# Ordering of the q and k transposes, the score matmuls and the own-key matmuls in the TensorE attention step

A Trainium2 kernel in raw Bass, reviewed for correctness before it was run.

## The reference

~~~python
import numpy as np
import jax
import jax.numpy as jnp
def _softmax(x, axis=-1):
    return jax.nn.softmax(x, axis=axis)
def _gelu(x):
    return jax.nn.gelu(x, approximate=True)
def _silu(x):
    return jax.nn.silu(x)
def _sigmoid(x):
    return jax.nn.sigmoid(x)
def _layernorm(x, axis=-1, eps=1e-05):
    m = jnp.mean(x, axis=axis, keepdims=True)
    v = jnp.var(x, axis=axis, keepdims=True)
    return (x - m) / jnp.sqrt(v + eps)
def _scatter_add(tgt, idx, src, axis=0):
    return tgt.at[idx].add(src)
def _segment_sum(src, seg, n):
    return jax.ops.segment_sum(src, seg, n)
kernel_name = 'mk_seq_postln_d1_jaxref_r4_9938ad'
def setup_inputs(seed: int=0):
    np.random.seed(seed)
    _w = jnp.asarray
    def _L0_attn_setup():
        import jax, jax.numpy as jnp
        import numpy as np
        DIM = 256
        HEADS = 16
        HEAD_DIM = DIM // HEADS
        SCALE = float(HEAD_DIM ** (-0.25))
        ROPE_BASE = 10000.0
        def apply_rope(x):
            B, N, H, D = x.shape
            half = D // 2
            inv_freq = 1.0 / ROPE_BASE ** (jnp.arange(half, dtype=jnp.float32) / half)
            freqs = jnp.arange(N, dtype=jnp.float32)[:, None] * inv_freq[None, :]
            cos = jnp.cos(freqs)[None, :, None, :].astype(x.dtype)
            sin = jnp.sin(freqs)[None, :, None, :].astype(x.dtype)
            x1, x2 = (x[..., :half], x[..., half:])
            return jnp.concatenate([x1 * cos - x2 * sin, x1 * sin + x2 * cos], axis=-1)
        key = jax.random.key(seed)
        k1, k2, k3 = jax.random.split(key, 3)
        x = jax.random.normal(k1, (4, 1024, DIM), dtype=jnp.float32)
        w_qkv = jax.random.normal(k2, (DIM, 3 * DIM), dtype=jnp.float32) * 0.02
        w_out = jax.random.normal(k3, (DIM, DIM), dtype=jnp.float32) * 0.02
        return {'x': x, 'w_qkv': w_qkv, 'w_out': w_out}
    _L0_attn_in = _L0_attn_setup()
    def _L0_ffn_setup():
        import jax, jax.numpy as jnp
        import numpy as np
        TOP_K = 32
        TEMPERATURE = 1.0
        PARAM_SCALE = 0.02
        def _compose_weight(logits, A, B):
            vals, idx = jax.lax.top_k(logits, TOP_K)
            w = jax.nn.softmax(vals / TEMPERATURE)
            A_sel = A[idx]
            B_sel = B[idx]
            return jnp.einsum('k,kir,kro->io', w, A_sel, B_sel)
        key = jax.random.key(seed)
        ks = jax.random.split(key, 7)
        B, S, D, F, P, R = (2, 256, 256, 1024, 64, 64)
        x = jax.random.normal(ks[0], (B, S, D), dtype=jnp.float32)
        fc1_A = jax.random.normal(ks[1], (P, D, R), dtype=jnp.float32) * PARAM_SCALE
        fc1_B = jax.random.normal(ks[2], (P, R, F), dtype=jnp.float32) * PARAM_SCALE
        fc2_A = jax.random.normal(ks[3], (P, F, R), dtype=jnp.float32) * PARAM_SCALE
        fc2_B = jax.random.normal(ks[4], (P, R, D), dtype=jnp.float32) * PARAM_SCALE
        fc1_logits = jax.random.normal(ks[5], (P,), dtype=jnp.float32)
        fc2_logits = jax.random.normal(ks[6], (P,), dtype=jnp.float32)
        return {'x': x, 'fc1_A': fc1_A, 'fc1_B': fc1_B, 'fc2_A': fc2_A, 'fc2_B': fc2_B, 'fc1_logits': fc1_logits, 'fc2_logits': fc2_logits}
    _L0_ffn_in = _L0_ffn_setup()
    _d = {'L0_attn_x': _L0_attn_in['x'], 'L0_attn_w_qkv': _L0_attn_in['w_qkv'], 'L0_attn_w_out': _L0_attn_in['w_out'], 'L0_ffn_fc1_A': _L0_ffn_in['fc1_A'], 'L0_ffn_fc1_B': _L0_ffn_in['fc1_B'], 'L0_ffn_fc2_A': _L0_ffn_in['fc2_A'], 'L0_ffn_fc2_B': _L0_ffn_in['fc2_B'], 'L0_ffn_fc1_logits': _L0_ffn_in['fc1_logits'], 'L0_ffn_fc2_logits': _L0_ffn_in['fc2_logits']}
    _x0 = _d['L0_attn_x']
    _d['L0_attn_x'] = jax.random.normal(jax.random.fold_in(jax.random.key(seed), 1), (8, 1024, 256), dtype=_x0.dtype)
    del _x0
    return _d
def reference(L0_attn_x, L0_attn_w_qkv, L0_attn_w_out, L0_ffn_fc1_A, L0_ffn_fc1_B, L0_ffn_fc2_A, L0_ffn_fc2_B, L0_ffn_fc1_logits, L0_ffn_fc2_logits):
    def _L0_attn_ref(x, w_qkv, w_out):
        import jax, jax.numpy as jnp
        import numpy as np
        DIM = 256
        HEADS = 16
        HEAD_DIM = DIM // HEADS
        SCALE = float(HEAD_DIM ** (-0.25))
        ROPE_BASE = 10000.0
        def apply_rope(x):
            B, N, H, D = x.shape
            half = D // 2
            inv_freq = 1.0 / ROPE_BASE ** (jnp.arange(half, dtype=jnp.float32) / half)
            freqs = jnp.arange(N, dtype=jnp.float32)[:, None] * inv_freq[None, :]
            cos = jnp.cos(freqs)[None, :, None, :].astype(x.dtype)
            sin = jnp.sin(freqs)[None, :, None, :].astype(x.dtype)
            x1, x2 = (x[..., :half], x[..., half:])
            return jnp.concatenate([x1 * cos - x2 * sin, x1 * sin + x2 * cos], axis=-1)
        B, N, D = x.shape
        qkv = x @ w_qkv
        q, k, v = jnp.split(qkv, 3, axis=-1)
        q = q.reshape(B, N, HEADS, HEAD_DIM)
        k = k.reshape(B, N, HEADS, HEAD_DIM)
        v = v.reshape(B, N, HEADS, HEAD_DIM)
        q = apply_rope(q)
        k = apply_rope(k)
        q = jax.nn.elu(q * SCALE) + 1.0
        k = jax.nn.elu(k * SCALE) + 1.0
        qT = jnp.moveaxis(q, 1, 0)
        kT = jnp.moveaxis(k, 1, 0)
        vT = jnp.moveaxis(v, 1, 0)
        kv0 = jnp.zeros((B, HEADS, HEAD_DIM, HEAD_DIM), dtype=q.dtype)
        ks0 = jnp.zeros((B, HEADS, HEAD_DIM), dtype=q.dtype)
        def step(carry, qkv_t):
            kv, ks = carry
            qt, kt, vt = qkv_t
            kv = kv + jnp.einsum('bhd,bhm->bhdm', kt, vt)
            ks = ks + kt
            denom = jnp.maximum(jnp.einsum('bhd,bhd->bh', qt, ks), 1e-06)
            out_t = jnp.einsum('bhd,bhdm->bhm', qt, kv) / denom[..., None]
            return ((kv, ks), out_t)
        _, outT = jax.lax.scan(step, (kv0, ks0), (qT, kT, vT))
        out = jnp.moveaxis(outT, 0, 1).reshape(B, N, D)
        return out @ w_out
    def _L0_ffn_ref(x, fc1_A, fc1_B, fc2_A, fc2_B, fc1_logits, fc2_logits):
        import jax, jax.numpy as jnp
        import numpy as np
        TOP_K = 32
        TEMPERATURE = 1.0
        PARAM_SCALE = 0.02
        def _compose_weight(logits, A, B):
            vals, idx = jax.lax.top_k(logits, TOP_K)
            w = jax.nn.softmax(vals / TEMPERATURE)
            A_sel = A[idx]
            B_sel = B[idx]
            return jnp.einsum('k,kir,kro->io', w, A_sel, B_sel)
        W1 = _compose_weight(fc1_logits, fc1_A, fc1_B)
        W2 = _compose_weight(fc2_logits, fc2_A, fc2_B)
        h = jax.nn.gelu(jnp.einsum('bsd,df->bsf', x, W1))
        return jnp.einsum('bsf,fd->bsd', h, W2)
    x = L0_attn_x
    x = _layernorm(x + _L0_attn_ref(x, L0_attn_w_qkv, L0_attn_w_out), axis=-1)
    x = _layernorm(x + _L0_ffn_ref(x, L0_ffn_fc1_A, L0_ffn_fc1_B, L0_ffn_fc2_A, L0_ffn_fc2_B, L0_ffn_fc1_logits, L0_ffn_fc2_logits), axis=-1)
    return x
_drawn_inputs = setup_inputs
def setup_inputs(seed=0):
    import zlib
    import numpy as np
    out = dict(_drawn_inputs(seed))
    spreads = {}
    factors = {'L0_attn_w_qkv': 6.397,
     'L0_attn_w_out': 6.432,
     'L0_ffn_fc1_A': 8.0,
     'L0_ffn_fc1_B': 8.0,
     'L0_ffn_fc2_A': 8.0,
     'L0_ffn_fc2_B': 8.0,
     'L0_ffn_fc1_logits': 8.0,
     'L0_ffn_fc2_logits': 8.0}
    for name, (base, spread) in spreads.items():
        noise = np.random.default_rng([zlib.crc32(name.encode()), seed]).standard_normal(out[name].shape)
        drawn = base * np.exp(spread * noise) if base else spread * noise
        out[name] = jnp.asarray(drawn.astype(out[name].dtype))
    for name, factor in factors.items():
        out[name] = (out[name] * factor).astype(out[name].dtype)
    return out
~~~

## The kernel before

This version failed with a data race:

~~~text
PsumBankConflict: PSUM bank conflict (core 0): PE WRITE(psum) and the earlier Activation READ(psum) both use PSUM bank 7, partitions 0-31, and nothing orders them: the earlier instruction is Activation instruction #17 and engine PE is only synchronized with Activation instructions through #16. Two engines may not access one 2048-byte PSUM bank within the same 32-partition quadrant at the same time, reads included and whether or not their bytes overlap (here partitions 0-127 on Activation and 0-63 on PE): the bank is one single-ported RAM per partition and the hardware does not arbitrate. On trn2 the NEFF runs to completion and NRT reports TRAINIUM_NC_ERROR_TYPE_PSUM_COLLISION (NRT_EXEC_COMPLETED_WITH_ERR, code 1004), a colliding read can return corrupted data and a colliding Activation or DVE write is mostly dropped; measured for every pairing of a PE write, an Activation read or write and a DVE read or write in one block, clean across quadrants and across banks. Order the two with a semaphore wait, or put them on different banks. (neuron-cc's scheduler fences such pairs, in a pass concourse does not run; Tile serializes the accesses to each PSUM bank.)
Prior Instruction I-894 : ACT Activation out=[dt.float32@qT_set:[[256, 128], [1, 256]]] in=[dt.float32@psum_set+3584:[[4096, 128], [1, 256]], 0, 1, 0] func=ActivationFunctionType.Copy  update:S[qT_ready]++1
[cut]
~~~

Parts that the change does not touch are left out, as marked.

~~~python
from contextlib import ExitStack
import concourse.bass as bass
from concourse import mybir
F32 = mybir.dt.float32
F32R = mybir.dt.float32r
U32 = mybir.dt.uint32
ALU = mybir.AluOpType
ACT = mybir.ActivationFunctionType
AX = mybir.AxisListType
P = 128
BATCH, SEQ, DIM = 8, 1024, 256
HEADS, HD = 16, 16
HALF = 64
TILES = BATCH * SEQ // P
TILES_PER_SEQ = SEQ // P
KT = DIM // P
FFN = 1024
PRIMS, TOPK, RANK = 64, 32, 64
PAIRS = TOPK // 2
SLOTS = 4
ROUNDS = PAIRS // SLOTS
GROUP = 4
GROUPS = TILES // GROUP
FB = FFN // P
RING = 4
SPLITS = 2
LN_EPS = 1e-5
DEN_MIN = 1e-6
NEG = -3.0e38
CONSTS = dict(tri=P, tri_rest=P, score_mask=HALF, head_mask=P, ident=P, even=1, odd=1)
# ... lines 31 to 36 left out
def build_program(nc, xT, x, w_qkv, w_out, consts, rope_table, logits, factors, out):
    with ExitStack() as ctx:
        def sb(name, shape, dt=F32):
            return ctx.enter_context(nc.sbuf_tensor(name, shape, dt))
        def sem(name):
            return ctx.enter_context(nc.semaphore(name))
        psum = ctx.enter_context(nc.psum_tensor("psum", [P, 8, 512], F32))
# ... lines 44 to 64 left out
        rope_cos, rope_sin, roped, feat_exp, feat_relu = (scratch[:, i] for i in range(5))
        feat = sb("feat", [P, 2, 2 * DIM])
        v_pad = sb("v_pad", [P, 2, HEADS, 2 * HD])
        den_prod = sb("den_prod", [P, DIM])
# ... lines 69 to 109 left out
        b_scores = psum[:, 4:8, :]
        b_kT, b_qT = bank[6][:, 0:DIM], bank[7][:, 0:DIM]
        def flat(a):
            return a.rearrange("p a d -> p (a d)")
# ... lines 114 to 122 left out
        (x_high, x_low, qk_ready, v_ready, qk_used, v_used, roped_ready, exp_done, relu_done, feat_ready,
         carry_ready, ksum_ready, ksum_used, den_done, den_max_done, den_inv_done, qnorm_ready,
         state_ready, mid_ready, own_done, kT_psum, qT_psum, kT_ready, qT_ready, scores_ready,
         scores_masked, o_ready, o_high, o_used, o_low, y_ready, y_used, stats1_ready) = (sem(n) for n in (
             "x_high", "x_low", "qk_ready", "v_ready", "qk_used", "v_used", "roped_ready", "exp_done", "relu_done",
             "feat_ready", "carry_ready", "ksum_ready", "ksum_used", "den_done", "den_max_done", "den_inv_done",
             "qnorm_ready", "state_ready", "mid_ready", "own_done", "kT_psum", "qT_psum",
             "kT_ready", "qT_ready", "scores_ready", "scores_masked", "o_ready", "o_high", "o_used", "o_low",
             "y_ready", "y_used", "stats1_ready"))
        (factor_high, factor_low, pair_summed, moment_step, w1_high, w1_low, w2_high, w2_low, var1_ready,
# ... lines 133 to 148 left out
        def at(t, least):
            return t >= least if isinstance(t, int) else least <= 1
        def before(t, end):
            return t < end if isinstance(t, int) else True
        def group_loop(engine, step):
            step(0, True, True)
# ... lines 155 to 158 left out
        def starts_late(g):
            return not isinstance(g, int) or g > 0
        @block.sync
        def _(sp):
# ... lines 163 to 176 left out
            def gather(fc, n, s, first):
                if not first:
                    sp.wait_ge(factor_low, fc * PAIRS + n - SLOTS + 1)
                for half in range(2):
# ... lines 181 to 219 left out
        def _(pool):
# ... lines 221 to 229 left out
            def split_o(n):
# ... lines 231 to 233 left out
                nc.gpsimd.tensor_tensor(oT_low, oT[:], oT_high.bitcast(F32), ALU.subtract).then_inc(o_low, 1)
            def step(t, parity, number):
                if before(t, TILES - 1):
                    rope_sum(t + 1)
                if at(t, 1):
                    split_o(t - 1)
                if before(t, TILES - 3):
                    split_x(t + 3, 1 - parity)
            nc.gpsimd.memset(v_pad[:], 0.0).then_inc(zeroed, 1)
            nc.gpsimd.memset(exponent[:], -0.5).then_inc(zeroed, 1)
# ... lines 244 to 256 left out
        def _(act):
            copy = nc.scalar.activation
            def split_x(n, p, loads):
                act.wait_ge(s_xin[p], 16 * loads)
                if not (isinstance(n, int) and n < 2):
                    act.wait_ge(v_ready, n - 1)
                copy(xT_high[:, p], xT_in[:, p], ACT.Copy).then_inc(x_high, 1)
            def move_v(n, p):
                act.wait_ge(v_ready, n + 1)
                if isinstance(n, int) and n < 2:
                    act.wait_ge(zeroed, 2)
                dst = v_pad[:, p].rearrange("k (a b) c -> k a (b c)", b=2)
# ... lines 269 to 276 left out
            def move_o(n):
# ... lines 278 to 282 left out
                copy(oT[:], o, ACT.Copy).then_inc(o_used, 1)
            def step(t, parity, number):
                act.wait_ge(kT_psum, t + 1)
                copy(kT[:], b_kT.rearrange("p (k n) -> p k n", k=KT), ACT.Copy).then_inc(kT_ready, 1)
                if at(t, 1):
                    move_o(t - 1)
                if before(t, TILES - 1):
                    features(t + 1)
                    move_v(t + 1, 1 - parity)
                act.wait_ge(qT_psum, t + 1)
                q = b_qT.rearrange("p (k n) -> p k n", k=KT)
                copy(qT_heads[:, :, 0, :], q, ACT.Copy, scale=const("even")).then_inc(qT_ready, 1)
                copy(qT_heads[:, :, 1, :], q, ACT.Copy, scale=const("odd")).then_inc(qT_ready, 1)
                copy(qT[:], q, ACT.Copy).then_inc(qT_ready, 1)
                if before(t, TILES - 3):
                    split_x(t + 3, 1 - parity, number + 2 if parity == 1 else number + 1)
            split_x(0, 0, 1)
            for k in range(KT):
# ... lines 301 to 317 left out
            def split_factors(fc, n, s):
                act.wait_ge(s_slot[s], 32 * (fc * ROUNDS + n + 1))
                pair = fc * PAIRS + n * SLOTS + s
                if not (isinstance(n, int) and fc == 0 and n == 0 and s < SPLITS):
                    act.wait_ge(pair_summed, pair - SPLITS + 1)
                copy(factor_hl[:, 0, s % SPLITS, DIM:], slot[:, s, DIM:], ACT.Copy)
# ... lines 324 to 346 left out
            def group_step(g, has_next, has_third):
                for f in range(FB):
                    act.wait_ge(h_psum, g * FB + f + 1)
                    if f == 0 and starts_late(g):
                        act.wait_ge(y2_psum, g * GROUP)
                    copy(hT_hl[:, 0, f, :], bank[f % RING], ACT.Gelu_apprx_tanh)
# ... lines 353 to 359 left out
        def _(dve):
# ... lines 361 to 371 left out
            for r in range(TOPK // 8):
# ... lines 373 to 375 left out
                if r < TOPK // 8 - 1:
                    chained(nc.vector.match_replace(logit_sb[:], top_val[:, eight], logit_sb[:], NEG))
            nc.vector.tensor_scalar(neg_max[:], top_val[:, 0:1], -1.0, None, ALU.mult).then_inc(topk_done, 1)
            for k in range(KT):
                dve.wait_ge(w_high, k + 1)
# ... lines 381 to 398 left out
            def finish_features(n, p):
                dve.wait_ge(exp_done, n + 1)
                dve.wait_ge(relu_done, n + 1)
                nc.vector.scalar_tensor_tensor(out=feat[:, p, :], in0=feat_exp, scalar=1.0, in1=feat_relu,
                                               op0=ALU.min, op1=ALU.add).then_inc(feat_ready, 1)
            def mask_state(which):
# ... lines 405 to 407 left out
            def carry(t, new_sequence):
                if new_sequence is True:
                    nc.vector.memset(b_acc, 0.0).then_inc(topk_step, 1)
                    dve.wait_ge(topk_step, steps[0] + 1)
                elif new_sequence is not None:
                    with dve.If_eq(dve.to_reg(new_sequence % (TILES_PER_SEQ // 2)), 0):
                        dve.wait_ge(own_done, t)
                        nc.vector.memset(b_acc, 0.0)
                        nc.vector.drain()
                if at(t, 1):
                    dve.wait_ge(own_done, t)
                mask_state(0).then_inc(carry_ready, 1)
            def fence(semaphore, value):
                dve.wait_ge(semaphore, value)
                nc.vector.tensor_copy(fence_out[:], const("even"))
            def moments(stats, n, base, mean, var, signal):
# ... lines 424 to 427 left out
                dve.wait_ge(moment_step, base + 1)
                v.tensor_scalar(mean[:], moment_sum[:, 0:n], 0.5, None, ALU.mult)
                v.tensor_tensor(moment_sq[:, 0:n], moment_dif[:, 0:n], moment_dif[:, 0:n], ALU.mult)
                v.tensor_scalar(moment_var[:, 0:n], moment_m2[:, 0:n], 1.0 / DIM, LN_EPS, ALU.mult, ALU.add)\
                    .then_inc(moment_step, 1)
                dve.wait_ge(moment_step, base + 2)
                v.scalar_tensor_tensor(out=var[:], in0=moment_sq[:, 0:n], scalar=0.25, in1=moment_var[:, 0:n],
                                       op0=ALU.mult, op1=ALU.add).then_inc(signal, 1)
            def layer_norm1(n, p, loads):
                dve.wait_ge(s_res[p], 16 * loads)
                dve.wait_ge(y_ready, n + 1)
                row = flat(stream[:, bass.ds(n, 1), :])
                nc.vector.tensor_tensor(row, b_y[:, 0:DIM], row, ALU.add).then_inc(y_used, 1)
                fence(y_used, n + 1)
                nc.vector.bn_stats(flat(stats1[:, bass.ds(n, 1), :]), row).then_inc(stats1_ready, 1)
            def step(t, parity, number):
                if isinstance(t, int):
                    carry(t, True if t == 0 else None)
                else:
                    carry(t, number - 1 if parity == 0 else None)
                dve.wait_ge(ksum_ready, t + 1)
                nc.vector.tensor_tensor(den_prod[:], feat[:, parity, 0:DIM], b_ksum, ALU.mult).then_inc(ksum_used, 1)
                dve.wait_ge(ksum_used, t + 1)
                nc.vector.tensor_reduce(den[:], den_prod[:].rearrange("p (h c) -> p h c", c=HD), AX.X, ALU.add)\
                    .then_inc(den_done, 1)
                dve.wait_ge(den_done, t + 1)
                nc.vector.tensor_scalar(den_max[:], den[:], DEN_MIN, None, ALU.max).then_inc(den_max_done, 1)
                dve.wait_ge(den_max_done, t + 1)
                nc.vector.reciprocal(den_inv[:], den_max[:]).then_inc(den_inv_done, 1)
                dve.wait_ge(den_inv_done, t + 1)
                nc.vector.tensor_tensor(q_norm[:].rearrange("p (h c) -> p h c", c=HD),
                                        feat[:, parity, 0:DIM].rearrange("p (h c) -> p h c", c=HD),
                                        den_inv[:].unsqueeze(2).broadcast_to([P, HEADS, HD]), ALU.mult).then_inc(qnorm_ready, 1)
                if before(t, TILES - 1):
                    finish_features(t + 1, 1 - parity)
                if at(t, 1):
                    layer_norm1(t - 1, 1 - parity, number if parity == 1 else number - 1)
                dve.wait_ge(state_ready, 2 * t + 1)
                mask_state(1).then_inc(mid_ready, 1)
                for part in range(2):
                    dve.wait_ge(scores_ready, 2 * t + part + 1)
                    tiles = slice(2 * part, 2 * part + 2)
                    nc.vector.tensor_tensor(
                        scores_sb[:, tiles], b_scores[:, tiles, 0:4 * HALF].rearrange("p r (h q) -> p r h q", h=4),
                        const("score_mask").unsqueeze(1).unsqueeze(1).broadcast_to([P, 2, 4, HALF]),
                        ALU.mult).then_inc(scores_masked, 1)
                if before(t, TILES - 2):
                    rope(t + 2)
            rope(0)
            dve.wait_ge(w_high, KT + 1)
            nc.vector.tensor_tensor(wout_hl[:, 1].rearrange("p k n -> p (k n)"), raw_out,
                                    wout_hl[:, 0].rearrange("p k n -> p (k n)").bitcast(F32), ALU.subtract).then_inc(w_low, 1)
            dve.wait_ge(top_exp_done, 1)
            chained(nc.vector.reciprocal(top_inv[:], top_sum[:]))
            chained(nc.vector.tensor_scalar(top_scaled[:], top_exp[:], top_inv[:, 0:1], None, ALU.mult))
            for fc in range(2):
                last = nc.vector.tensor_scalar(top_w[:, fc, :], top_scaled[:], const("ident")[0:2, fc:fc + 1], None, ALU.mult)
            last.then_inc(top_w_done, 1)
            finish_features(0, 0)
            dve.wait_ge(bcast_ready, 1)
            nc.vector.tensor_copy(factor_w[:], b_y[:, DIM:DIM + 2 * PAIRS].rearrange("p (f n) -> p f n", f=2))\
                .then_inc(factor_w_ready, 1)
            rope(1)
            tile_loop(dve, step)
            def split_factors(fc, n, s):
                pair = fc * PAIRS + n * SLOTS + s
                dve.wait_ge(s_slot[s], 32 * (fc * ROUNDS + n + 1))
                dve.wait_ge(factor_high, pair + 1)
                high, low = factor_hl[:, 0, s % SPLITS], factor_hl[:, 1, s % SPLITS]
                nc.vector.tensor_tensor(low[:, DIM:], slot[:, s, DIM:], high[:, DIM:].bitcast(F32), ALU.subtract)
                nc.vector.scalar_tensor_tensor(out=low[:, 0:DIM], in0=slot[:, s, 0:DIM],
                                               scalar=factor_w[:, fc, bass.ds(n * SLOTS + s, 1)],
                                               in1=high[:, 0:DIM].bitcast(F32), op0=ALU.mult,
                                               op1=ALU.subtract).then_inc(factor_low, 1)
            def normalise1(g):
                for j in range(GROUP):
                    t = g * GROUP + j
                    row = flat(stream[:, bass.ds(t, 1), :])
                    nc.vector.tensor_scalar(row, row, mean1[:, bass.ds(t, 1)],
                                            rstd1[:, bass.ds(t, 1)], ALU.subtract, ALU.mult).then_inc(x1_ready, 1)
            def split_x1T(g, first_bank):
                for k in range(KT):
                    dve.wait_ge(x1T_high, 2 * g + k + 1)
                    nc.vector.tensor_tensor(x1T_hl[:, 1, k, :], bank[first_bank + k], x1T_hl[:, 0, k, :].bitcast(F32),
                                            ALU.subtract).then_inc(x1T_low, 1)
            for s in range(SLOTS):
                split_factors(0, 0, s)
                if s == SPLITS - 1:
                    layer_norm1(TILES - 1, 1, TILES // 2)
                    dve.wait_ge(stats1_ready, TILES)
                    moments(stats1, TILES, 0, mean1, var1, var1_ready)
            with dve.Fori(1, ROUNDS) as n:
                for s in range(SLOTS):
                    split_factors(0, n, s)
            for s in range(SLOTS):
                split_factors(1, 0, s)
                dve.wait_ge(w1_high, s + 1)
                part = slice(s % 2 * 512, (s % 2 + 1) * 512)
                nc.vector.tensor_tensor(w1_hl[:, 1, s // 2, part], bank[s], w1_hl[:, 0, s // 2, part].bitcast(F32),
                                        ALU.subtract).then_inc(w1_low, 1)
                if s == 0:
                    dve.wait_ge(rstd1_ready, 1)
                    normalise1(0)
            split_x1T(0, 0)
            with dve.Fori(1, ROUNDS) as n:
                for s in range(SLOTS):
                    split_factors(1, n, s)
            for k in range(2):
                dve.wait_ge(w2_high, k + 1)
                high, low = (w2_hl[:, i, 4 * k:4 * k + 4, :].rearrange("p (c f) n -> p c (f n)", c=2) for i in range(2))
                nc.vector.tensor_tensor(low, psum[:, 4 + 2 * k:6 + 2 * k, :], high.bitcast(F32),
                                        ALU.subtract).then_inc(w2_low, 1)
            def finish_group(g):
                dve.wait_ge(rstd2_ready, g + 1)
                for j in range(GROUP):
                    row = flat(stream[:, bass.ds(g * GROUP + j, 1), :])
                    last = nc.vector.tensor_scalar(row, row, mean2[:, j:j + 1], rstd2[:, j:j + 1], ALU.subtract, ALU.mult)
                last.then_inc(result_ready, 1)
            def group_step(g, has_next, has_third):
                for f in range(FB):
                    if f == 2 and starts_late(g):
                        finish_group(g - 1)
                    dve.wait_ge(h_act, g * FB + f + 1)
                    nc.vector.tensor_tensor(hT_hl[:, 1, f, :], gelu_out[:, f % 2], hT_hl[:, 0, f, :].bitcast(F32),
                                            ALU.subtract).then_inc(h_low, 1)
                if has_next:
                    split_x1T(g + 1, 4)
                for j in range(GROUP):
                    n = g * GROUP + j
                    row = flat(stream[:, bass.ds(n, 1), :])
                    dve.wait_ge(y2_psum, n + 1)
                    dve.wait_ge(x1_ready, n + 1)
                    nc.vector.tensor_tensor(row, bank[6 + j % 2][:, 0:DIM], row, ALU.add).then_inc(y2_added, 1)
                    fence(y2_added, n + 1)
                    nc.vector.bn_stats(stats2[:, j, :], row).then_inc(stats2_ready, 1)
                    if j == 0 and has_third:
                        normalise1(g + 2)
                dve.wait_ge(stats2_ready, (g + 1) * GROUP)
                moments(stats2, GROUP, 2 + 2 * g, mean2, var2, var2_ready)
            normalise1(1)
            group_loop(dve, group_step)
            finish_group(GROUPS - 1)
        @block.tensor
        def _(pe):
            mm = nc.tensor.matmul
            def split_product(to, left, right, start=True, first=True, last=True):
                terms = ((0, 0), (0, 1), (1, 0))
                for i, (a, b) in enumerate(terms):
                    product = mm(to, left[a], right[b], start=start and first and i == 0,
                                 stop=(last and i == 2) or not start, skip_group_check=not start)
                return product
            def project_qk(n, p, ks=range(KT)):
                pe.wait_ge(x_high, n + 1)
                pe.wait_ge(x_low, n + 1)
                if at(n, 1):
                    pe.wait_ge(qk_used, n)
                for k in ks:
                    last = split_product(b_qk, (xT_high[:, p, k * P:(k + 1) * P], xT_low[:, p, k * P:(k + 1) * P]),
                                         (wqkv_hl[:, 0, k, 0:2 * DIM], wqkv_hl[:, 1, k, 0:2 * DIM]),
                                         first=(k == 0), last=(k == KT - 1))
                if k == KT - 1:
                    last.then_inc(qk_ready, 1)
            def project_v(n, p):
                if at(n, 1):
                    pe.wait_ge(v_used, n)
                    if not (isinstance(n, int) and n == 1):
                        pe.wait_ge(o_used, n - 1)
                for k in range(KT):
                    last = split_product(b_v, (xT_high[:, p, k * P:(k + 1) * P], xT_low[:, p, k * P:(k + 1) * P]),
                                         (wqkv_hl[:, 0, k, 2 * DIM:], wqkv_hl[:, 1, k, 2 * DIM:]),
                                         first=(k == 0), last=(k == KT - 1))
                last.then_inc(v_ready, 1)
            def output_projection(t):
                pe.wait_ge(o_high, t + 1)
                pe.wait_ge(o_low, t + 1)
                if at(t, 1):
                    pe.wait_ge(y_used, t)
                for k in range(KT):
                    last = split_product(b_y[:, 0:DIM], (oT_high[:, k, :], oT_low[:, k, :]),
                                         (wout_hl[:, 0, k, :], wout_hl[:, 1, k, :]), first=(k == 0), last=(k == KT - 1))
                last.then_inc(y_ready, 1)
            def add_to_state(half, parity):
                rows = slice(half * HALF, (half + 1) * HALF)
                values = v_pad[rows, parity].rearrange("k (a b) c -> k a (b c)", b=2)
                values = values.rearrange("k a (b c) -> k a b c", c=HD)[:, :, 0:4:3, :]
                for k in range(KT):
                    last = mm(b_state[:, k * P:(k + 1) * P], feat[rows, parity, DIM + k * P:DIM + (k + 1) * P],
                              values[:, 4 * k:4 * k + 4], start=False, stop=True, skip_group_check=True)
                last.then_inc(state_ready, 1)
            def transpose(to, src):
                for k in range(KT):
                    last = nc.tensor.transpose(to[:, k * P:(k + 1) * P], src[:, k * P:(k + 1) * P], const("ident"))
                return last
            def transpose_k(n, p):
                pe.wait_ge(feat_ready, n + 1)
                transpose(b_kT, feat[:, p, DIM:2 * DIM]).then_inc(kT_psum, 1)
            def step(t, parity, number):
                pe.wait_ge(feat_ready, t + 1)
                pe.wait_ge(carry_ready, t + 1)
                mm(b_ksum, const("tri"), feat[:, parity, DIM:2 * DIM], start=False, stop=True,
                   skip_group_check=True).then_inc(ksum_ready, 1)
                if before(t, TILES - 1):
                    project_v(t + 1, 1 - parity)
                pe.wait_ge(ksum_used, t + 1)
                pe.wait_ge(v_used, t + 1)
                add_to_state(0, parity)
                if at(t, 1):
                    output_projection(t - 1)
                pe.wait_ge(qnorm_ready, t + 1)
                transpose(b_qT, q_norm).then_inc(qT_psum, 1)
                if before(t, TILES - 2):
                    project_qk(t + 2, parity)
                pe.wait_ge(kT_ready, t + 1)
                pe.wait_ge(qT_ready, 3 * t + 2)
                for part in range(2):
                    for k in range(KT):
                        for half in range(2):
                            span = slice(half * HALF, (half + 1) * HALF)
                            for r in (2 * part, 2 * part + 1):
                                rows = slice(32 * r, 32 * r + 32)
                                last = mm(b_scores[span, r, k * P:(k + 1) * P], kT[rows, k, span],
                                          qT_heads[rows, k, :, span], start=True, stop=True)
                    last.then_inc(scores_ready, 1)
                pe.wait_ge(mid_ready, t + 1)
                mm(b_ksum, const("tri_rest"), feat[:, parity, DIM:2 * DIM], start=False, stop=True,
                   skip_group_check=True)
                add_to_state(1, parity)
                pe.wait_ge(qT_ready, 3 * t + 3)
                if before(t, TILES - 1):
                    pe.wait_ge(v_used, t + 2)
                elif at(t, 1):
                    pe.wait_ge(o_used, t)
                for k in range(KT):
                    for half in range(2):
                        if half == 1:
                            pe.wait_ge(scores_masked, 2 * t + k + 1)
                        mm(b_o[:, k * P + half * HALF:k * P + (half + 1) * HALF], state_sb[:, half, k, :],
                           qT[:, k, half * HALF:(half + 1) * HALF], start=(half == 0 and k == 0), stop=False,
                           skip_group_check=True)
                def own_keys(half):
                    span = slice(half * HALF, (half + 1) * HALF)
                    for h in range(4):
                        for r in range(4):
                            column = h // 2 * P + half * HALF
                            last = mm(b_o[32 * r:32 * r + 32, column:column + HALF],
                                      v_pad[span, parity, h // 2 * 8 + 2 * r + h % 2, :], scores_sb[span, r, h, :],
                                      start=False, stop=True, skip_group_check=True)
                    return last
                own_keys(0).then_inc(own_done, 1)
                if before(t, TILES - 1):
                    transpose_k(t + 1, 1 - parity)
                pe.wait_ge(own_done, t + 1)
                own_keys(1).then_inc(o_ready, 1)
            pe.wait_ge(w_high, KT)
            pe.wait_ge(w_low, KT)
            project_qk(0, 0)
            project_v(0, 0)
            pe.wait_ge(s_const, 16)
            pe.wait_ge(top_w_done, 1)
            for fc in range(2):
                for half in range(2):
                    last = mm(b_y[half * RANK:(half + 1) * RANK, DIM + fc * PAIRS:DIM + (fc + 1) * PAIRS],
                              const("tri")[0:2, RANK:2 * RANK], top_w[:, fc, half:TOPK:2], start=True, stop=True)
            last.then_inc(bcast_ready, 1)
            project_qk(1, 1)
            pe.wait_ge(factor_w_ready, 1)
            pe.wait_ge(w_low, KT + 1)
            transpose_k(0, 0)
            tile_loop(pe, step)
            output_projection(TILES - 1)
            def add_pair(fc, n, s, first):
                pe.wait_ge(factor_low, fc * PAIRS + n * SLOTS + s + 1)
                part = [factor_hl[:, i, s % SPLITS] for i in range(2)]
                if fc == 0:
                    products = [(bank[2 * m + c], slice(m * P, (m + 1) * P), slice(DIM + c * 512, DIM + (c + 1) * 512),
                                 first) for m in range(KT) for c in range(2)]
                else:
                    products = [(bank[4 + f // 2][:, (f % 2) * DIM:(f % 2 + 1) * DIM],
                                 slice(DIM + f * P, DIM + (f + 1) * P), slice(0, DIM), first and f % 2 == 0)
                                for f in range(FB)]
                for to, left, right, start in products:
                    for i, (a, b) in enumerate(((0, 0), (0, 1), (1, 0))):
                        last = mm(to, part[a][:, left], part[b][:, right], start=start and i == 0, stop=True,
                                  skip_group_check=True)
                last.then_inc(pair_summed, 1)
            def transpose_x1(g, first_bank):
                pe.wait_ge(x1_copied, 16 * (g + 1))
                for k in range(KT):
                    for j in range(GROUP):
                        last = nc.tensor.transpose(bank[first_bank + k][:, j * P:(j + 1) * P],
                                                   x1_group[:, j, k * P:(k + 1) * P], const("ident"))
                    last.then_inc(x1T_psum, 1)
            pe.wait_ge(qk_used, TILES)
            pe.wait_ge(o_used, TILES)
            for s in range(SLOTS):
                if s == 0:
                    pe.wait_ge(y_used, TILES)
                add_pair(0, 0, s, s == 0)
            with pe.Fori(1, ROUNDS) as n:
                for s in range(SLOTS):
                    add_pair(0, n, s, False)
            for s in range(SLOTS):
                add_pair(1, 0, s, s == 0)
            pe.wait_ge(w1_low, SLOTS)
            transpose_x1(0, 0)
            with pe.Fori(1, ROUNDS) as n:
                for s in range(SLOTS):
                    add_pair(1, n, s, False)
            def group_step(g, has_next, has_third):
                pe.wait_ge(x1T_low, 2 * g + 2)
                if not starts_late(g):
                    pe.wait_ge(w1_low, SLOTS)
                for f in range(FB):
                    if f >= RING or starts_late(g):
                        pe.wait_ge(h_act, g * FB + f - RING + 1)
                    for k in range(KT):
                        last = split_product(bank[f % RING], [w1_hl[:, i, k, f * P:(f + 1) * P] for i in range(2)],
                                             [x1T_hl[:, i, k, :] for i in range(2)], first=(k == 0), last=(k == KT - 1))
                    last.then_inc(h_psum, 1)
                if not starts_late(g):
                    pe.wait_ge(w2_low, 2)
                if has_next:
                    transpose_x1(g + 1, 4)
                for j in range(GROUP):
                    n = g * GROUP + j
                    if j >= 2 or starts_late(g):
                        pe.wait_ge(y2_added, n - 1)
                    for f in range(FB):
                        if j == 0:
                            pe.wait_ge(h_low, g * FB + f + 1)
                        last = split_product(bank[6 + j % 2][:, 0:DIM], [hT_hl[:, i, f, j * P:(j + 1) * P] for i in range(2)],
                                             [w2_hl[:, i, f, :] for i in range(2)], first=(f == 0), last=(f == FB - 1))
                    last.then_inc(y2_psum, 1)
            group_loop(pe, group_step)
def shape_constants():
    import numpy as np
    cols, ncols = const_columns()
    c = np.zeros((P, ncols), np.float32)
    i = np.arange(P)
    c[:, slice(*cols["tri"])] = i[:, None] <= i[None, :]
    c[:, slice(*cols["tri_rest"])] = i[:, None] > i[None, :]
    c[:, slice(*cols["score_mask"])] = (i[:, None] % HALF) <= i[None, :HALF]
    c[:, slice(*cols["head_mask"])] = (i[:, None] // HD) == (i[None, :] // HD)
    c[:, slice(*cols["ident"])] = i[:, None] == i[None, :]
    c[:, cols["even"][0]] = i // HD % 2 == 0
    c[:, cols["odd"][0]] = i // HD % 2 == 1
    half = HD // 2
    exps = np.arange(half, dtype=np.float32) / np.float32(half)
    inv_freq = np.float32(1.0) / np.power(np.float32(10000.0), exps)
    angle = np.arange(SEQ, dtype=np.float32)[:, None] * inv_freq[None, :]
    scale = np.float32(HD ** -0.25)
    cos, sin = np.cos(angle) * scale, np.sin(angle) * scale
    rope = np.concatenate([cos, cos, -sin, sin], axis=1).astype(np.float32)
    return c, np.ascontiguousarray(rope.reshape(TILES_PER_SEQ, P, 2 * HD).transpose(1, 0, 2))
def kernel(L0_attn_x, L0_attn_w_qkv, L0_attn_w_out, L0_ffn_fc1_A, L0_ffn_fc1_B, L0_ffn_fc2_A, L0_ffn_fc2_B,
           L0_ffn_fc1_logits, L0_ffn_fc2_logits):
    import numpy as np
    import concourse.bacc as bacc
    from concourse.bass_utils import run_bass_kernel_spmd
    consts, rope = shape_constants()
    x = np.ascontiguousarray(np.asarray(L0_attn_x)).reshape(TILES * P, DIM)
    xT = np.ascontiguousarray(x.reshape(TILES, P, KT, P).transpose(0, 3, 2, 1)).reshape(TILES, P, DIM)
    a1, b1 = np.asarray(L0_ffn_fc1_A), np.asarray(L0_ffn_fc1_B)
    a2, b2 = np.asarray(L0_ffn_fc2_A), np.asarray(L0_ffn_fc2_B)
    arrays = {
        "xT": xT,
        "x": x,
        "w_qkv": np.ascontiguousarray(np.asarray(L0_attn_w_qkv)),
        "w_out": np.ascontiguousarray(np.asarray(L0_attn_w_out)),
        "consts": consts,
        "rope_table": rope,
        "logits": np.stack([np.asarray(L0_ffn_fc1_logits), np.asarray(L0_ffn_fc2_logits)]),
        "factors1": np.ascontiguousarray(np.concatenate([a1.transpose(0, 2, 1), b1], axis=2)),
        "factors2": np.ascontiguousarray(np.concatenate([b2, a2.transpose(0, 2, 1)], axis=2)),
    }
    nc = bacc.Bacc("TRN2", target_bir_lowering=False, num_devices=1)
    ap = {n: nc.dram_tensor(n, a.shape, mybir.dt.from_np(a.dtype), kind="ExternalInput").ap() for n, a in arrays.items()}
    out = nc.dram_tensor("out", (TILES * P, DIM), F32, kind="ExternalOutput").ap()
    build_program(nc, ap["xT"], ap["x"], ap["w_qkv"], ap["w_out"], ap["consts"], ap["rope_table"], ap["logits"],
                  (ap["factors1"], ap["factors2"]), out)
    r = run_bass_kernel_spmd(nc, [arrays], core_ids=[0])
    return r.results[0]["out"].reshape(BATCH, SEQ, DIM)
~~~

## The change

The score matmuls reuse the PSUM banks that hold the transposed k and q, so TensorE now waits for all three ScalarE copies of the transposed q before it writes any score. The later wait for the third copy becomes redundant and is dropped. The wait that separates the two own-key passes moves inside the next tile's k transpose, ahead of its last matmul, so that this transpose runs between the wait and the second pass. On the last tile, which has no next transpose, the wait stays where it was.

~~~diff
--- before.py
+++ after.py
@@ -613,15 +613,17 @@
                 for k in range(KT):
                     last = mm(b_state[:, k * P:(k + 1) * P], feat[rows, parity, DIM + k * P:DIM + (k + 1) * P],
                               values[:, 4 * k:4 * k + 4], start=False, stop=True, skip_group_check=True)
                 last.then_inc(state_ready, 1)
-            def transpose(to, src):
+            def transpose(to, src, before_last=None):
                 for k in range(KT):
+                    if k == KT - 1 and before_last is not None:
+                        before_last()
                     last = nc.tensor.transpose(to[:, k * P:(k + 1) * P], src[:, k * P:(k + 1) * P], const("ident"))
                 return last
-            def transpose_k(n, p):
+            def transpose_k(n, p, before_last=None):
                 pe.wait_ge(feat_ready, n + 1)
-                transpose(b_kT, feat[:, p, DIM:2 * DIM]).then_inc(kT_psum, 1)
+                transpose(b_kT, feat[:, p, DIM:2 * DIM], before_last).then_inc(kT_psum, 1)
             def step(t, parity, number):
                 pe.wait_ge(feat_ready, t + 1)
                 pe.wait_ge(carry_ready, t + 1)
                 mm(b_ksum, const("tri"), feat[:, parity, DIM:2 * DIM], start=False, stop=True,
@@ -637,9 +639,9 @@
                 transpose(b_qT, q_norm).then_inc(qT_psum, 1)
                 if before(t, TILES - 2):
                     project_qk(t + 2, parity)
                 pe.wait_ge(kT_ready, t + 1)
-                pe.wait_ge(qT_ready, 3 * t + 2)
+                pe.wait_ge(qT_ready, 3 * t + 3)
                 for part in range(2):
                     for k in range(KT):
                         for half in range(2):
                             span = slice(half * HALF, (half + 1) * HALF)
@@ -651,9 +653,8 @@
                 pe.wait_ge(mid_ready, t + 1)
                 mm(b_ksum, const("tri_rest"), feat[:, parity, DIM:2 * DIM], start=False, stop=True,
                    skip_group_check=True)
                 add_to_state(1, parity)
-                pe.wait_ge(qT_ready, 3 * t + 3)
                 if before(t, TILES - 1):
                     pe.wait_ge(v_used, t + 2)
                 elif at(t, 1):
                     pe.wait_ge(o_used, t)
@@ -674,10 +675,11 @@
                                       start=False, stop=True, skip_group_check=True)
                     return last
                 own_keys(0).then_inc(own_done, 1)
                 if before(t, TILES - 1):
-                    transpose_k(t + 1, 1 - parity)
-                pe.wait_ge(own_done, t + 1)
+                    transpose_k(t + 1, 1 - parity, lambda: pe.wait_ge(own_done, t + 1))
+                else:
+                    pe.wait_ge(own_done, t + 1)
                 own_keys(1).then_inc(o_ready, 1)
             pe.wait_ge(w_high, KT)
             pe.wait_ge(w_low, KT)
             project_qk(0, 0)
~~~

## The check

The check is the build for the chip, then a run in the instruction-level simulator with its race detector on. The run must end, and the outputs must be finite and agree with the reference within bounds. The ways it can end:

A. it passes
B. a data race: two accesses to the same memory (SBUF, PSUM or DRAM) that nothing orders, a PSUM bank conflict among them
C. a semaphore race: a wait that different increments can meet, or an increment or clear that is not ordered with a wait and can change what the wait sees
D. deadlock or hang: instructions wait on each other for ever, whether the build finds the cycle, the simulator stops, or the run times out
E. NaN or inf turns up in an output or on the way
F. wrong values: finite, but they differ from the reference by more than the check allows
G. a read of memory that was never written or still holds another tile's data, or an access out of bounds
H. the build refuses the kernel: no space, an operand or instruction that the hardware rules do not allow, or a check of the builder such as low-precision accumulation
I. the chip stops the program with an error

## The review, before the run

**Bank 7 (q transpose, scores r=3).** This is the bank that raced.
- The writer is `transpose(b_qT, q_norm)`. The readers are three ScalarE copies per tile, each incrementing `qT_ready`.
- After tile t the count is 3(t+1) = 3t+3, and `pe.wait_ge(qT_ready, 3 * t + 3)` now precedes every score matmul. For t=0 that is 3, which covers the copy named in the report.
- `copy(qT[:], q, ACT.Copy)` needs only `qT_psum`, already incremented, so the larger value adds no cycle.
- The later read of `qT` for `b_o` follows this wait in TensorE order, so dropping the second wait is safe.
- VectorE's previous read of bank 7 is the part-1 mask of tile t-1. TensorE passed `scores_masked` 2(t-1)+2 in that step, before this transpose.

**Bank 6 (k transpose, scores r=2).**
- The score write waits `kT_ready` t+1.
- The transpose for t+1 comes after `pe.wait_ge(scores_masked, 2 * t + k + 1)` with k=1, which is 2t+2, so both mask reads are done.
- ScalarE's next read waits `kT_psum`, and is therefore ordered after VectorE through TensorE.

**Own-key passes.**
- Pass 0 uses rows 0-63 and pass 1 rows 64-127, and both write `b_o`. By the Trainium skill's PSUM page, different row tiles may not write one bank and quadrant together, so the wait matters.
- With KT=2, `before_last` runs at k=1 and emits `own_done >= t+1` before `own_keys(1)`.
- The increment is on pass 0's last matmul, earlier in TensorE's own stream, so it cannot block for ever.
- The lambda is called at once, so it binds the current `t`. The `else` branch covers t=63. The q transpose and `transpose_k(0, 0)` pass no callback.

**Bank 1 (`b_ksum`, `b_state`).** The alternation is closed by `carry_ready`, `ksum_ready`, `ksum_used`, `state_ready` 2t+1, `mid_ready`, then `own_done`. The new-sequence memset waits `own_done` t. Accumulating without a start flag onto zeros is right whichever way the written bits stand.

**`b_v` and `b_o`** appear to share a bank.
- `project_v(t+1)` waits `o_used` t.
- The `b_o` start waits `v_used` t+2, which ScalarE reaches only after `move_o(t-1)`.
- The one start flag per tile clears bits on all quadrants. The remaining first writes overwrite and the own-key writes add.

**`b_qk` and `b_y`.** `qk_used`, `y_used` and `factor_w_ready` guard them.

**SBUF reuse.**
- `kT`, `qT` and `qT_heads` are rewritten only after a later TensorE transpose has signalled.
- `scores_sb` is rewritten after the next `scores_ready`.
- `feat[1-parity]` is rewritten after `own_done` t, and `v_pad[1-parity]` after `o_ready` t.

**Deadlock trace for step t.**
- ScalarE runs kT copy, `move_o(t-1)`, `features(t+1)`, `move_v(t+1)`, then waits `qT_psum`.
- TensorE reaches the q transpose after `project_v(t+1)` and `output_projection(t-1)`. These need only earlier ScalarE work, GpSimd's `split_o(t-1)` and, for `y_used`, VectorE's earlier `layer_norm1(t-2)`.
- `feat_ready` t+2, needed by the k transpose, comes from `finish_features(t+1)`, which VectorE runs before its score waits.
- No cycle appears.

**Phase change and FFN.** `qk_used`, `o_used` and `y_used` at TILES free banks 0-3. Banks 4-7 were released by the last `scores_masked` and `qT_ready`. `w1_low`, `w2_low`, `x1T_low`, `h_act` and `y2_added` order the later reuse.

**Numerics and layouts.** No operand, shape or arithmetic changes. Masks and head indexing (`h//2*8 + 2r + h%2`) agree between `qT_heads`, scores and `v_pad`.

**Least trusted place.** The earlier run stopped in tile 0's score matmuls, so everything after them has not been shown to run. The omitted bodies (`rope`, `features`, `move_o`, `split_o`, the DMA loops) cannot be read here. Inside the visible part, `add_to_state(1, parity)` follows the full-row `tri_rest` matmul into the bank of `b_ksum` and `b_state` without a wait. `own_keys(0)` follows full-row matmuls into `b_o` in the same way. Each pair shares array rows and is issued in order, so neither should count as two concurrent row tiles.

Chances: A 75%, B 11%, C 2%, D 3%, E 1%, F 4%, G 2%, H 1%, I 1%.

Forecast: A

## The result

The version passed the check.

## Why

**Bank 7, q transpose against scores.** This is where the earlier try decides. Each tile, ScalarE makes three copies out of `b_qT`, and each ends in `.then_inc(qT_ready, 1)`. After tile t the count is therefore 3t + 3.

The earlier version released the scores at `pe.wait_ge(qT_ready, 3 * t + 2)`, so two copies were known to be done. The third, `copy(qT[:], q, ACT.Copy)`, could still be reading. `b_scores` is `psum[:, 4:8, :]`, so r = 3 lies in bank 7, the same bank as `b_qT`. The tool named that copy: it has output `qT_set`, input at `psum_set+3584` (7 × 512 elements) and the update `S[qT_ready]++1`. It reported TensorE as synchronized only through Activation instruction #16, with the copy at #17.

The new line, `pe.wait_ge(qT_ready, 3 * t + 3)`, stands before every score matmul and covers all three copies. A value one lower is exactly the wait of the version that raced.

**The dropped second wait.** TensorE reads `qT` later, in the `b_o` matmuls. The wait that went was for the same value, 3t + 3, and TensorE has already passed it in the same step. The larger early wait adds no cycle: the third copy follows the first two in ScalarE's stream with no further wait, and TensorE already waited for those two.

**Bank 6, k transpose against scores.** Score writes for r = 2 come after `pe.wait_ge(kT_ready, t + 1)`. The next tile's transpose overwrites that bank only after the `b_o` loop, whose wait `pe.wait_ge(scores_masked, 2 * t + k + 1)` reaches 2t + 2 at k = 1. Both VectorE mask reads are then complete. Moving the k transpose ahead of that loop would let TensorE write while VectorE may still be reading (not run).

**The two own-key passes.** Both add into `b_o`, from rows 0-63 and then from rows 64-127. Pass 0 ends in `own_keys(0).then_inc(own_done, 1)`. With KT = 2, `before_last()` runs at k = 1, so the order in TensorE's stream is:

- pass 0
- the first k transpose
- the wait for `own_done` at t + 1
- the second k transpose
- pass 1

The increment stands earlier in the same stream than the wait, so the wait can be met. The callback runs while the step is being emitted and uses that step's `t`.

The slip to fear was the last tile. It has no next k transpose, so without the `else` branch the two passes would have stood there with no wait between them (not run).

**What the evidence does not settle.** Two edits were made together, and no run shows either alone. The report explains the first. The earlier run stopped on bank 7, so it says nothing about whether the old place of the `own_done` wait was at fault. Moving it is order-preserving by reading. The pass covers the left-out bodies as a whole, but the printed lines do not show how each of them is ordered.

## On a chip

No chip run is shown. The Trainium skill's PSUM page says that two TensorE writes from different row tiles of one tiling mode into one bank and quadrant at the same time raise a collision, or at one or two columns give silently wrong sums. Nothing shown says whether the simulator models that overlap.

## The review in hindsight

The forecast of A was right. The deciding step was the count "After tile t the count is 3(t+1) = 3t+3", joined to the fact that the wait now precedes every score matmul. The review also looked for a cycle through the raised wait and closed it, since the third copy has no wait after `qT_psum`.

It treated the moved `own_done` wait as a change of its own, placed `before_last` at k = 1 and checked the last tile's `else` branch. That is the right treatment of an edit the report does not mention.

Two statements are not read straight off the printed lines. "The earlier run stopped in tile 0's score matmuls" gives a tile number that the report does not contain and the review did not count out, though a copy numbered as low as Activation instruction #17 fits tile 0. "Bank 1 (`b_ksum`, `b_state`)" gives a bank number although the definitions of those views are left out, and the number is wrong: both are slices of `b_acc`, which is bank 2. Neither carried the forecast. The first did no more than say how little of the kernel had been shown to run.

The visible place named as least trusted, row-sliced matmuls after full-row ones with no wait, drew no report in the run.

## What to carry to other kernels

When a PSUM bank is reused within a step, count every reader's increment per trip and set the writer's wait to the full count, even if the writer needs only some of the copies as operands. In the earlier run, one short was a bank conflict. When a wait moves into a callback or a conditional path, check that every trip still emits it, the last one included, and, where the same engine makes the increment, that it stands earlier in that engine's stream. A run that stops at its first fault says nothing about the code after it.
